# A change to a kernel

A Trainium2 kernel in raw Bass. Each change is traced through the code before it is run; then its result is given, and at the end why.

## The inputs

From the reference program:

~~~python
kernel_name = 'mk_seq_preln_d2_jaxref_r8_7f4aa4'
~~~

The reference program's inputs, by name, type and shape:

~~~text
L0_attn_inputs: float32 [2, 1024, 128]
L0_attn_W_qkv: float32 [128, 4096]
L0_attn_W_out: float32 [2048, 128]
L0_ffn_w_gate: int32 [384, 128]
L0_ffn_w_up: int32 [384, 128]
L0_ffn_w_down: int32 [128, 384]
L1_attn_Wq: float32 [128, 1024]
L1_attn_Wk: float32 [128, 1024]
L1_attn_Wv: float32 [128, 1024]
L1_attn_Wo: float32 [1024, 128]
L1_attn_bo: float32 [128]
L1_ffn_gate_w: float32 [8, 128]
L1_ffn_w1: float32 [8, 128, 128]
L1_ffn_b1: float32 [8, 128]
L1_ffn_w2: float32 [8, 128, 128]
L1_ffn_b2: float32 [8, 128]
~~~

## The kernel

This version passes the check below. Parts that the changes do not touch are left out, as marked.

~~~python
import numpy as np
import concourse.bass as bass
from concourse import mybir
from contextlib import ExitStack
F32 = mybir.dt.float32
F32R = mybir.dt.float32r
I32 = mybir.dt.int32
ALU = mybir.AluOpType
ACT = mybir.ActivationFunctionType
AX = mybir.AxisListType
P = 128
C = 128
BATCH = 2
SEQ = 1024
TOK = BATCH * SEQ
NT = TOK // P
QT = SEQ // P
D = 64
KVH = 16
FH = 384
E = 8
LAG = 3
WARM = 46
KEEP = 12
CAP = int(1.25 * TOK / E)
EPS = 1e-5
MASKED = -1e34
LANES = 4
def alibi_slopes(n):
    base = 2.0 ** (-2.0 ** (-(np.log2(n) - 3)))
    return (base ** np.arange(1, n + 1, dtype=np.float32)).astype(np.float32)
class Core:
    def __init__(self, nc, ctx):
        self.nc = nc
        def sb(name, shape, dt=F32):
            return ctx.enter_context(nc.sbuf_tensor(name, shape, dt))
        def ps(name, cols):
            return ctx.enter_context(nc.psum_tensor(name, [P, cols], F32))
# ... lines 39 to 47 left out
def wait(eng, sem, value):
    if isinstance(value, int) and value <= 0:
        return
    eng.wait_ge(sem, value)
class Norm:
    def __init__(self, core, ctx):
        nc = core.nc
        self.core = core
        def sb(n, shape, dt=F32):
            return ctx.enter_context(nc.sbuf_tensor(f"norm_{n}", shape, dt))
        def sem(n):
            return ctx.enter_context(nc.semaphore(f"norm_{n}"))
        self.xn = [sb(f"xn{k}", [P, LANES, C]) for k in range(3)]
        self.square_of = sb("square_of", [P, LANES, C])
        self.sum, self.neg_mean, self.squares = sb("sum", [P, NT]), sb("neg_mean", [P, NT]), sb("squares", [P, NT])
        self.var, self.std = sb("var", [P, NT]), sb("std", [P, NT])
        self.rstd, self.tmp = sb("rstd", [P, NT]), sb("tmp", [P, NT])
        self.xh = sb("xh", [P, TOK], F32R)
        self.xl = sb("xl", [P, TOK], F32R)
        self.last_out = [None, None]
        self.first_use = sb("first_use", [1, 1])
        self.dve_done = sem("dve_done")
# ... lines 70 to 79 left out
    def cols(self, G):
        return slice(G % 4 * LANES, (G % 4 + 1) * LANES)
    def bank(self, G):
        if G // 4 % 2 == 0 or G % 4 == 3:
            return self.core.TP[G % 2][:]
        if G % 4 == 0:
            return self.core.S[0][:, 0:512]
        return self.core.ring[(self.last_out[G // 8] + G % 4) % 3][:]
    def then(self, dve, ins):
        self.steps_done += 1
        ins.then_inc(self.dve_done, 1)
        dve.wait_ge(self.dve_done, self.steps_done)
    def stats(self, dve, G):
        nc, s = self.core.nc, self.cols(G)
        self.then(dve, nc.vector.reduce_sum(self.sum[:, s], self.core.x[:, s, :], axis=AX.X))
        nc.vector.tensor_scalar(self.neg_mean[:, s], self.sum[:, s], -1.0 / C, None, ALU.mult)\
            .then_inc(self.mean_ready, 1)
    def variance(self, dve, G):
        s = self.cols(G)
        dve.wait_ge(self.squared, G + 1)
        self.core.nc.vector.tensor_scalar(self.var[:, s], self.squares[:, s], 1.0 / C, EPS, ALU.mult, ALU.add)\
            .then_inc(self.var_ready, 1)
    def scale(self, dve, G):
        nc, s = self.core.nc, self.cols(G)
        dve.wait_ge(self.std_ready, G + 1)
        self.then(dve, nc.vector.reciprocal(self.rstd[:, s], self.std[:, s]))
        self.then(dve, nc.vector.tensor_tensor(self.tmp[:, s], self.rstd[:, s], self.rstd[:, s], ALU.mult))
        self.then(dve, nc.vector.tensor_tensor(self.tmp[:, s], self.tmp[:, s], self.var[:, s], ALU.mult))
        self.then(dve, nc.vector.tensor_scalar(self.tmp[:, s], self.tmp[:, s], -0.5, 1.5, ALU.mult, ALU.add))
        nc.vector.tensor_tensor(self.rstd[:, s], self.rstd[:, s], self.tmp[:, s], ALU.mult).then_inc(self.scaled, 1)
    def apply(self, eng, G):
        s = self.cols(G)
        eng.wait_ge(self.scaled, G + 1)
        wait(eng, self.turned, G - 2)
        for n, t in enumerate(range(s.start, s.stop)):
            tile = eng.tensor_scalar(self.xn[G % 3][:, n, :], self.core.x[:, t, :], self.neg_mean[:, t:t + 1],
                                     self.rstd[:, t:t + 1], ALU.add, ALU.mult)
        tile.then_inc(self.xn_ready, 1)
    def rest(self, dve, G):
        g = slice(G % 4 * 512, (G % 4 + 1) * 512)
        dve.wait_ge(self.rounded, G + 1)
        self.core.nc.vector.tensor_tensor(self.xl[:, g], self.bank(G), self.xh[:, g].bitcast(F32), ALU.subtract)\
            .then_inc(self.split, 1)
    def square(self, act, G, tiles=range(LANES)):
        act.wait_ge(self.mean_ready, G + 1)
        for n in tiles:
            t = G % 4 * LANES + n
            tile = self.core.nc.scalar.activation(self.square_of[:, n, :], self.core.x[:, t, :], ACT.Square,
                                                  bias=self.neg_mean[:, t:t + 1], accum_out=self.squares[:, t:t + 1])
        if n == LANES - 1:
            tile.then_inc(self.squared, 1)
    def root(self, act, G):
        s = self.cols(G)
        act.wait_ge(self.var_ready, G + 1)
        self.core.nc.scalar.activation(self.std[:, s], self.var[:, s], ACT.Sqrt).then_inc(self.std_ready, 1)
    def round(self, act, G):
        g = slice(G % 4 * 512, (G % 4 + 1) * 512)
        act.wait_ge(self.turned, G + 1)
        out = self.xT[:, g] if G // 4 == 3 else self.xh[:, g]
        self.core.nc.scalar.activation(out, self.bank(G), ACT.Copy).then_inc(self.rounded, 1)
    def turn(self, pe, G):
        pe.wait_ge(self.xn_ready, G + 1)
        if G == 15:
            pe.wait_ge(self.rounded, G)
        elif G // 4 % 2 == 0:
            wait(pe, self.split, G - 1)
        elif G == 7:
            pe.wait_ge(self.split, G)
        for n in range(LANES):
            last = self.core.nc.tensor.transpose(self.bank(G)[:, n * P:(n + 1) * P], self.xn[G % 3][:, n, :],
                                                 self.core.ident[:])
        last.then_inc(self.turned, 1)
class AttentionMemory:
    def __init__(self, core, ctx):
        def sb(n, shape, dt=F32):
            return ctx.enter_context(core.nc.sbuf_tensor(f"att_{n}", shape, dt))
        self.V = sb("V", [P, NT, KVH * D])
        self.rel = sb("rel", [P, SEQ])
        self.raw = [sb(f"raw{k}", [P, 2, P]) for k in range(2)]
        self.w_hi = [sb(f"w_hi{k}", [P, 2, P], F32R) for k in range(2)]
        self.w_lo = [sb(f"w_lo{k}", [P, 2, P], F32R) for k in range(2)]
        self.w_o = [sb(f"w_o{k}", [P, C]) for k in range(2)]
class Attention:
    def __init__(self, core, ctx, name, memory, norm, group, nq, w_q, w_k, w_out, slopes, ffn):
        nc = core.nc
        self.core, self.nq, self.name = core, nq, name
        self.norm, self.group, self.ffn = norm, group, ffn
# ... lines 167 to 169 left out
        self.w_q, self.w_k, self.w_out, self.slopes = w_q, w_k, w_out, slopes
        self.alibi = slopes is not None
        self.pairs = nq * KVH // 2
        self.units = BATCH * self.pairs
        self.n = self.units * QT
        def sem(n):
            return ctx.enter_context(nc.semaphore(f"{name}_{n}"))
# ... lines 177 to 196 left out
    def loop_memory(self, ctx):
        nc, name = self.core.nc, self.name
        def sb(n, shape, dt=F32):
            return ctx.enter_context(nc.sbuf_tensor(f"{name}_{n}", shape, dt))
        self.Qh0, self.Ql0 = ([sb(f"{n}{k}", [P, 512], F32R) for k in range(2)] for n in ("Qh0", "Ql0"))
        self.Kh0, self.Kl0 = ([sb(f"{n}{k}", [P, 512], F32R) for k in range(2)] for n in ("Kh0", "Kl0"))
        self.Qh1, self.Ql1 = (sb(n, [P, 512], F32R) for n in ("Qh1", "Ql1"))
        self.Kh1, self.Kl1 = (sb(n, [P, 512], F32R) for n in ("Kh1", "Kl1"))
        self.prob = [[sb(f"prob{h}{i}", [P, SEQ]) for i in range(4)] for h in range(2)]
        self.neg_max = sb("neg_max", [P, 2, 4])
        self.row_sum = sb("row_sum", [P, 2, 4])
        self.recip = sb("recip", [P, 2, 4])
        self.PT = [sb(f"PT{g}", [P, 2, 4 * (g + 1), 512]) for g in range(2)]
        self.o_sb = [sb(f"o_sb{i}", [P, 512]) for i in range(2)]
    def projected(self, s):
        u, t = (s + 6) // QT, s % QT
        if t not in (0, 2) or not 0 <= u < self.units:
            return ()
        return ((u, 2), (u, 3)) if t == 0 else ((u, 0), (u, 1))
    def split_count(self, u, m):
        return 4 * u + m
    def split_of(self, u, m):
        if m == 0:
            return self.Kh0[u % 2], self.Kl0[u % 2]
        if m == 1:
            return self.Qh0[u % 2], self.Ql0[u % 2]
        return (self.Kh1, self.Kl1) if m == 2 else (self.Qh1, self.Ql1)
    def chunks(self, e):
        return range(1 if e % QT < 4 else 2) if 0 <= e < self.n else range(0)
    def values_due(self, s):
        e = s - LAG - 4
        q, part = e // 4, e % 4
        if not 0 <= q < self.n // 4 or (q % 2 == 0 and part % 2):
            return None, ()
        return q, (range(0, 2), range(2, 3), range(3, 5), range(5, 8))[part] if q % 2 else (part, part + 1)
    def outed(self, s):
        for late in (7, 9):
            q = (s - LAG - late) // 4
            if 0 <= q < self.n // 4 and s == 4 * q + LAG + late and late == (9 if q % 2 else 7):
                return q
        return None
    def steps(self):
        return range(self.n + LAG + 7)
    def count_ring(self):
        self.fill, self.emptied, self.at, self.before, self.ring_fills = {}, [], [], [], []
        done = {"act": 0, "dve": 0}
        def add(key, engine, spare=None):
            r = self.fill[key] = len(self.emptied)
            done[engine] += 1
            self.emptied.append((engine, done[engine]))
            n = len(self.ring_fills)
            self.at.append(self.core.ring[n % 3][:] if spare is None else spare)
            self.before.append(self.ring_fills[n - 3] if spare is None and n >= 3 else None)
            if spare is None:
                self.ring_fills.append(r)
        for s in self.steps():
            e = s - LAG
            for c in self.chunks(e):
                add(("turn", e, c, 0), "act")
                add(("turn", e, c, 1), "dve", self.spare(s) if c == 1 else None)
            if (q := self.outed(s)) is not None:
                add(("out", q), "dve")
    def spare(self, s):
        return self.core.S[(1, 0, 1)[s % QT]][:, 512:1024] if s % QT < 3 else None
    def bank(self, r):
        return self.at[r]
    def wait_emptied(self, eng, r):
        engine, count = self.emptied[r]
        wait(eng, self.act_moved if engine == "act" else self.dve_moved, count)
    def wait_free(self, pe, r):
        if self.before[r] is not None:
            self.wait_emptied(pe, self.before[r])
    def last_turn(self, e, half):
        return self.fill["turn", e, self.chunks(e)[-1], half]
    def load(self, sp, p):
        raw, loaded = self.raw[p % 2], self.raw_loaded[p % 2]
        sp.dma_start(raw[:, 0, :], self.w_q[:, p * P:(p + 1) * P]).then_inc(loaded, 16)
        if self.nq == 2:
            for twice in range(2):
                sp.dma_start(raw[:, 1, twice * D:(twice + 1) * D], self.w_k[:, p * D:(p + 1) * D]).then_inc(loaded, 16)
        else:
            for half in range(2):
                sp.dma_start(raw[:, 1, half * D:(half + 1) * D],
                             self.w_k[:, (2 * p + half) * D:(2 * p + half + 1) * D]).then_inc(loaded, 16)
    def load_first(self, sp):
        self.load(sp, 0)
        self.load(sp, 1)
        self.load_out(sp, 0)
        self.load_out(sp, 1)
    def load_out(self, sp, p):
        sp.dma_start(self.w_o[p % 2][:], self.w_out[p * P:(p + 1) * P, :]).then_inc(self.w_o_loaded[p % 2], 16)
    def sync(self, sp):
        for p in range(2, self.pairs):
            sp.wait_ge(self.w_ready, p - 1)
            self.load(sp, p)
            sp.wait_ge(self.filled, self.fill["out", 2 * BATCH * (p - 2) + 3] + 1)
            self.load_out(sp, p)
# ... lines 294 to 308 left out
    def gpsimd(self, pool):
        nc = self.core.nc
        def norm(e):
            nk = (e % QT + 1) * P
            wait(pool, self.recip_done, e + 1)
            for h in range(2):
                p = self.prob[h][e % 4][:, 0:nk]
                nc.gpsimd.tensor_scalar(p, p, self.recip[:, h, e % 4:e % 4 + 1], 0.0, ALU.mult, ALU.add)\
                    .then_inc(self.normed, 1)
        if self.ffn is not None:
            self.ffn.cast(pool)
        for e in range(self.n):
            p = (e + 14) // (BATCH * QT)
            if e % (BATCH * QT) == 2 and 2 <= p < self.pairs:
                self.pool_weights(pool, p)
            norm(e)
        for g in range(3):
            self.norm.apply(pool, self.group + g)
    def distances(self, pool, ready, count):
        nc = self.core.nc
        if self.alibi:
            nc.gpsimd.iota(self.rel[:], pattern=[[8, SEQ]], base=-8 * (SEQ - P), channel_multiplier=-8,
                           allow_small_or_imprecise_dtypes=True).then_inc(ready, 1)
        else:
            nc.gpsimd.memset(self.rel[:], 0.0).then_inc(ready, 1)
        pool.wait_ge(ready, count + 1)
        nc.gpsimd.affine_select(out=self.rel[:], in_=self.rel[:], compare_op=ALU.is_ge, fill=MASKED,
                                base=SEQ - P, pattern=[[-1, SEQ]], channel_multiplier=1).then_inc(ready, 1)
    def tensor(self, pe):
        nc, core, n = self.core.nc, self.core, self.n
        def project(u, m):
            p, b, k = u // BATCH, u % BATCH, (u // BATCH) % 2
            part, half = 1 - m % 2, m // 2
            tok = slice(b * SEQ + half * 512, b * SEQ + (half + 1) * 512)
            if m == 0:
                wait(pe, self.w_ready, p + 1)
            if half == 0:
                wait(pe, self.split_lo, self.split_count(u, m) - 2 + 1)
            elif u > 0:
                wait(pe, self.maxed, 2 * (QT * u - 1) + m % 2 + 1)
            else:
                wait(pe, self.split_lo, self.split_count(u, m) - 2 + 1)
            if m != 2:
                e = (QT * (u - 1) - 2, QT * (u - 1) - 1, None, QT * u - 3)[m]
                if e >= 0:
                    self.wait_emptied(pe, self.fill["turn", e, 1, 1])
            out = core.S[m % 2][:, 512:1024]
            nc.tensor.matmul(out, self.w_hi[k][:, part, :], self.xh[:, tok], start=True, stop=False)
            nc.tensor.matmul(out, self.w_lo[k][:, part, :], self.xh[:, tok], start=False, stop=False)
            nc.tensor.matmul(out, self.w_hi[k][:, part, :], self.xl[:, tok], start=False, stop=True)\
                .then_inc(self.projects, 1)
        def scores(s):
            u, t = s // QT, s % QT
            if t % 4 == 0:
                wait(pe, self.split_lo, self.split_count(u, 1 if t == 0 else 3) + 1)
            products = []
            for c in self.chunks(s):
# ... lines 366 to 368 left out
                products += [(c, i, q, k, k0, k1) for i, (q, k) in enumerate(((qh, kh), (qh, kl), (ql, kh)))]
            if t == 4 and u == self.units - 1:
                for e in (s - 6, s - 5):
                    self.wait_emptied(pe, self.fill["turn", e, 1, 1])
            lead = 3 if t >= 5 else 0
            for j in range(len(products) + lead):
                for h in range(2):
                    i = j - lead * h
                    if not 0 <= i < len(products):
                        continue
                    c, part, q, k, k0, k1 = products[i]
                    if part == 0:
                        wait(pe, self.maxed, 2 * (s - 1) + h + 1)
                        if t == 4 and c == 1 and h == 0 and u + 1 < self.units:
                            wait(pe, self.split_lo, self.split_count(u + 1, 1) + 1)
                    rows = slice(h * D, (h + 1) * D)
                    mm = nc.tensor.matmul(core.S[h][:, k0:k1], q[rows, :], k[rows, 0:k1 - k0],
                                          start=(part == 0), stop=(part == 2))
                    if i == len(products) - 1:
                        mm.then_inc(self.scored, 1)
        def wait_spare(s):
            u, t = s // QT, s % QT
            if t == 0:
                wait(pe, self.maxed, 2 * s)
            elif u < self.units:
                wait(pe, self.split_lo, self.split_count(u, 1 + t) + 1)
        def turn(e, c):
            rs = [self.fill["turn", e, c, half] for half in range(2)]
            tiles = range(4 * c, min(4 * c + 4, e % QT + 1))
            for h in range(2):
                wait(pe, self.normed, 2 * e + h + 1)
                for k in tiles:
                    for half in range(2):
                        if h == 0 and k == tiles[0]:
                            self.wait_free(pe, rs[half])
                            if half == 1 and c == 1 and e % QT >= 5:
                                wait_spare(e + LAG)
                        rows, col = slice(half * D, (half + 1) * D), (h * len(tiles) + k - tiles[0]) * D
                        mm = nc.tensor.transpose(self.bank(rs[half])[:, col:col + D],
                                                 self.prob[h][e % 4][rows, k * P:(k + 1) * P], core.ident[rows, rows])
                        if h == 1 and k == tiles[-1]:
                            mm.then_inc(self.filled, 1)
        def values(q, k):
            u, g = q // 2, q % 2
            p, b = u // BATCH, u % BATCH
            if k == 0:
                for half in range(2):
                    self.wait_emptied(pe, self.last_turn(4 * q + 3, half))
                wait(pe, self.o_copied, q)
                if q == 0 and self.ffn is not None:
                    wait(pe, self.ffn.copied, 3)
            lo = max(0, k - 4 * g) * P
            for h in range(2):
                j = p if self.nq == 2 else 2 * p + h
                mm = nc.tensor.matmul(core.O[h * D:(h + 1) * D, lo:512], self.V[:, b * QT + k, j * D:(j + 1) * D],
                                      self.PT[g][:, h, k, lo:512], start=(k == 0), stop=(k == 4 * g + 3))
            if k == 4 * g + 3:
                mm.then_inc(self.valued, 1)
        def out(q):
            p = q // 2 // BATCH
            wait(pe, self.o_copied, q + 1)
            if q % 4 == 0:
                wait(pe, self.w_o_loaded[p % 2], 16 * (p // 2 + 1))
            r = self.fill["out", q]
            self.wait_free(pe, r)
            for k in range(4):
                mm = nc.tensor.matmul(self.bank(r)[:, k * C:(k + 1) * C], self.o_sb[q % 2][:, k * P:(k + 1) * P],
                                      self.w_o[p % 2][:], start=True, stop=True)
            mm.then_inc(self.filled, 1)
        for m in range(2):
            project(0, m)
        for s in self.steps():
            e = s - LAG
            turns = self.chunks(e)
            if 0 in turns:
                turn(e, 0)
            if s < n:
                scores(s)
            if 1 in turns:
                turn(e, 1)
            for pj in self.projected(s)[:1]:
                project(*pj)
            if (q := self.outed(s)) is not None:
                out(q)
            for pj in self.projected(s)[1:]:
                project(*pj)
            q, tiles = self.values_due(s)
            for k in tiles:
                values(q, k)
            if self.ffn is not None and 3 <= s <= 5:
                self.ffn.turn(pe, s - 3)
            if s == n + 6:
                self.norm.turn(pe, self.group)
        last = self.ring_fills.index(self.fill["out", n // 4 - 1])
        for g in (1, 2):
            self.wait_emptied(pe, self.ring_fills[last + g - 3])
            self.norm.turn(pe, self.group + g)
    def scalar(self, act):
        nc, core, n = self.core.nc, self.core, self.n
        def project(u, m):
            wait(act, self.projects, self.split_count(u, m) + 1)
            nc.scalar.activation(self.split_of(u, m)[0][:], core.S[m % 2][:, 512:1024], ACT.Copy)\
                .then_inc(self.split_hi, 1)
        def exp(e, h):
            nk = (e % QT + 1) * P
            wait(act, self.maxed, 2 * e + h + 1)
            if e >= 4:
                wait(act, self.recip_done, e - 3)
            p = self.prob[h][e % 4]
            nc.scalar.activation(p[:, 0:nk], p[:, 0:nk], ACT.Exp, bias=self.neg_max[:, h, e % 4:e % 4 + 1], scale=-1.0,
                                 accum_out=self.row_sum[:, h, e % 4:e % 4 + 1]).then_inc(self.exped, 1)
        def move(e, c):
            t, r = e % QT, self.fill["turn", e, c, 0]
            nk, q0 = min(4, t + 1 - 4 * c), (t % 4) * P
            wait(act, self.filled, r + 1)
            if t % 4 == 0:
                wait(act, self.valued, e // 4 - 1)
            nc.scalar.activation(self.PT[t // 4][:, :, 4 * c:4 * c + nk, q0:q0 + D],
                                 self.bank(r)[:, 0:2 * nk * D].rearrange("p (h k q) -> p h k q", h=2, q=D), ACT.Copy)\
                .then_inc(self.act_moved, 1)
        for m in range(2):
            project(0, m)
        for s in self.steps():
            turns = self.chunks(s - LAG)
            if 0 in turns:
                move(s - LAG, 0)
            if 0 <= s - 1 < n:
                exp(s - 1, 1)
            for pj in self.projected(s - 1)[1:]:
                project(*pj)
            if 1 in turns:
                move(s - LAG, 1)
            if s < n:
                exp(s, 0)
            for pj in self.projected(s)[:1]:
                project(*pj)
            q, tiles = self.values_due(s)
            if q is not None and tiles[-1] == 4 * (q % 2) + 3:
                wait(act, self.valued, q + 1)
                if q >= 2:
                    wait(act, self.filled, self.fill["out", q - 2] + 1)
                nc.scalar.activation(self.o_sb[q % 2][:], core.O[:], ACT.Copy).then_inc(self.o_copied, 1)
            if self.ffn is not None and 3 <= s <= 5:
                self.ffn.copy(act, s - 3)
            self.norm_scalar(act, s - n)
    def norm_scalar(self, act, late):
        norm, G = self.norm, self.group
        if -4 <= late < 0:
            norm.square(act, G, range(late + 4, late + 5))
        if late == 1:
            norm.square(act, G + 1, range(0, 2))
        if late == 2:
            norm.square(act, G + 1, range(2, LANES))
            norm.root(act, G)
            norm.root(act, G + 1)
            norm.square(act, G + 2)
            norm.root(act, G + 2)
        if late == 6:
            norm.round(act, G)
            if self.ffn is not None:
                self.core.nc.scalar.activation(norm.first_use[:], self.core.ones_row[:, 0:1], ACT.Silu)
    def vector(self, dve):
        nc, core, n = self.core.nc, self.core, self.n
        def project(u, m):
            hi, lo = self.split_of(u, m)
            wait(dve, self.split_hi, self.split_count(u, m) + 1)
            nc.vector.tensor_tensor(lo[:], core.S[m % 2][:, 512:1024], hi[:].bitcast(F32), ALU.subtract)\
                .then_inc(self.split_lo, 1)
        def most(s, h):
            t, p = s % QT, s // (BATCH * QT)
            nk = (t + 1) * P
            wait(dve, self.scored, 2 * s + h + 1)
            if s >= 4:
                wait(dve, self.filled, self.last_turn(s - 4, 1) + 1)
            if s >= 4:
                wait(dve, self.exped, 2 * (s - 4) + h + 1)
            slope = float(self.slopes[2 * p + h]) if self.alibi else 1.0
            nc.vector.tensor_tensor_reduce(
                out=self.prob[h][s % 4][:, 0:nk], in0=core.S[h][:, 0:nk], in1=self.rel[:, SEQ - nk:SEQ],
                scale=-slope / 8, scalar=3e38, op0=ALU.add, op1=ALU.min,
                accum_out=self.neg_max[:, h, s % 4:s % 4 + 1]).then_inc(self.maxed, 1)
        def move(e, c):
            t, r = e % QT, self.fill["turn", e, c, 1]
            nk, q0 = min(4, t + 1 - 4 * c), (t % 4) * P + D
            wait(dve, self.filled, r + 1)
            if t % 4 == 0:
                wait(dve, self.valued, e // 4 - 1)
            nc.vector.tensor_copy(self.PT[t // 4][:, :, 4 * c:4 * c + nk, q0:q0 + D],
                                  self.bank(r)[:, 0:2 * nk * D].rearrange("p (h k q) -> p h k q", h=2, q=D))\
                .then_inc(self.dve_moved, 1)
        def recip(e):
            wait(dve, self.exped, 2 * e + 2)
            if e >= 4:
                wait(dve, self.normed, 2 * (e - 4) + 2)
            i = e % 4
            nc.vector.reciprocal(self.recip[:, :, i:i + 1], self.row_sum[:, :, i:i + 1]).then_inc(self.recip_done, 1)
        def add(q):
            u, g = q // 2, q % 2
            r, i = self.fill["out", q], u % BATCH * QT + 4 * g
            wait(dve, self.filled, r + 1)
            if q >= 4:
                wait(dve, self.dve_moved, self.emptied[self.fill["out", q - 4]][1])
            x = core.x[:, i:i + 4, :]
            nc.vector.tensor_tensor(x, self.bank(r).rearrange("p (n c) -> p n c", c=C), x, ALU.add)\
                .then_inc(self.dve_moved, 1)
        for m in range(2):
            project(0, m)
        for s in self.steps():
            if 0 <= s - 2 < n:
                recip(s - 2)
            for pj in self.projected(s - 1)[:1]:
                project(*pj)
            turns = self.chunks(s - LAG)
            if 0 in turns:
                move(s - LAG, 0)
            if s < n:
                most(s, 0)
                most(s, 1)
            if 1 in turns:
                move(s - LAG, 1)
            if (q := self.outed(s)) is not None:
                add(q)
            for pj in self.projected(s - 1)[1:]:
                project(*pj)
            self.norm_vector(dve, s - n)
    def norm_vector(self, dve, late):
        norm, G = self.norm, self.group
        if late == 0:
            norm.variance(dve, G)
        if late == 2:
            norm.variance(dve, G + 1)
        for g in {-5: (0,), 1: (1,), 2: (2,)}.get(late, ()):
            wait(dve, self.dve_moved, self.emptied[self.fill["out", self.n // 4 - 4 + g]][1])
            norm.stats(dve, G + g)
        if late == 3:
            norm.scale(dve, G)
            norm.scale(dve, G + 1)
            norm.variance(dve, G + 2)
            norm.scale(dve, G + 2)
        if late == 6 and G // 4 < 3:
            norm.rest(dve, G)
class FeedForward:
    NF = FH // P
    SCALE = float(np.float32(1.0 / 127.0))
    def __init__(self, core, ctx, w_gate, w_up, w_down):
        nc = core.nc
        self.core = core
        self.sources = [w_gate.rearrange("(n f) c -> f n c", f=P), w_up.rearrange("(n f) c -> f n c", f=P),
                        w_down.rearrange("c (n f) -> c n f", f=P)]
        self.w_T = [ctx.enter_context(nc.sbuf_tensor(f"ffn_w_T{k}", [P, self.NF, P], F32 if k == 2 else F32R))
                    for k in range(3)]
        self.loaded = ctx.enter_context(nc.semaphore("ffn_loaded"))
        self.plain = ctx.enter_context(nc.semaphore("ffn_plain"))
        self.turned = ctx.enter_context(nc.semaphore("ffn_turned"))
        self.copied = ctx.enter_context(nc.semaphore("ffn_copied"))
    def borrow(self, PT):
        def view(h, k):
            return PT[:, h, k, 0:FH].rearrange("p (n c) -> p n c", c=P)
        self.w_int = [view(0, k).bitcast(I32) for k in range(3)]
        self.w_f = [view(1, k) for k in range(3)]
    def load(self, sp):
        for k in range(3):
            sp.dma_start(self.w_int[k], self.sources[k]).then_inc(self.loaded, 16)
    def cast(self, pool):
        pool.wait_ge(self.loaded, 48)
        for k in range(3):
            self.core.nc.gpsimd.tensor_copy(self.w_f[k], self.w_int[k]).then_inc(self.plain, 1)
    def turn(self, pe, k):
        pe.wait_ge(self.plain, k + 1)
        wait(pe, self.copied, k)
        for n in range(self.NF):
            mm = self.core.nc.tensor.transpose(self.core.O[:, n * P:(n + 1) * P], self.w_f[k][:, n, :],
                                               self.core.ident[:])
        mm.then_inc(self.turned, 1)
    def copy(self, act, k):
        act.wait_ge(self.turned, k + 1)
        self.core.nc.scalar.activation(self.w_T[k][:], self.core.O[:, 0:FH].rearrange("p (n c) -> p n c", c=P),
                                       ACT.Copy).then_inc(self.copied, 1)
class Values:
    def __init__(self, core, ctx, att, w_v):
        nc, name = core.nc, att.name
        self.core, self.att, self.w_v = core, att, w_v
        def sem(n):
            return ctx.enter_context(nc.semaphore(f"{name}_{n}"))
        self.wv = ctx.enter_context(nc.sbuf_tensor(f"{name}_wv", [P, KVH * D], F32))
        self.wvh = ctx.enter_context(nc.sbuf_tensor(f"{name}_wvh", [P, KVH * D], F32R))
        self.wvl = ctx.enter_context(nc.sbuf_tensor(f"{name}_wvl", [P, KVH * D], F32R))
        self.wv_loaded, self.wv_hi, self.wv_lo = sem("wv_loaded"), sem("wv_hi"), sem("wv_lo")
        self.done, self.by_act, self.by_dve = sem("v_done"), sem("v_act"), sem("v_dve")
    def load(self, sp):
        sp.dma_start(self.wv[:], self.w_v).then_inc(self.wv_loaded, 16)
    def split(self, pool):
        nc = self.core.nc
        pool.wait_ge(self.wv_loaded, 16)
        for half in range(2):
            cols = slice(512 * half, 512 * half + 512)
            nc.gpsimd.tensor_copy(self.wvh[:, cols], self.wv[:, cols]).then_inc(self.wv_hi, 1)
            pool.wait_ge(self.wv_hi, half + 1)
            nc.gpsimd.tensor_tensor(self.wvl[:, cols], self.wv[:, cols], self.wvh[:, cols].bitcast(F32), ALU.subtract)\
                .then_inc(self.wv_lo, 1)
    def split_hi(self, act):
        act.wait_ge(self.wv_loaded, 16)
        for half in range(2):
            cols = slice(512 * half, 512 * half + 512)
            self.core.nc.scalar.activation(self.wvh[:, cols], self.wv[:, cols], ACT.Copy).then_inc(self.wv_hi, 1)
    def split_lo(self, dve):
        for half in range(2):
            cols = slice(512 * half, 512 * half + 512)
            dve.wait_ge(self.wv_hi, half + 1)
            self.core.nc.vector.tensor_tensor(self.wvl[:, cols], self.wv[:, cols], self.wvh[:, cols].bitcast(F32),
                                              ALU.subtract).then_inc(self.wv_lo, 1)
    def product(self, pe, t):
        nc, att = self.core.nc, self.att
        if t % LANES == 0:
            pe.wait_ge(att.norm.split, att.group - 4 + t // LANES + 1)
        if t >= 2:
            pe.wait_ge(self.by_act, t - 1)
# ... lines 686 to 696 left out
    def act_move(self, act, t):
        act.wait_ge(self.done, t + 1)
        self.core.nc.scalar.activation(self.att.V[:, t, 0:512], self.core.S[t % 2][:, 0:512], ACT.Copy)\
            .then_inc(self.by_act, 1)
    def dve_move(self, dve, t):
        dve.wait_ge(self.done, t + 1)
        self.core.nc.vector.tensor_copy(self.att.V[:, t, 512:1024], self.core.S[t % 2][:, 512:1024])\
            .then_inc(self.by_dve, 1)
def busy(core, times):
    for _ in range(times):
        core.nc.tensor.transpose(core.O[:, 0:P], core.ident[:], core.ident[:])
def begin(core, norm, att, x_in, w_v, gate_w, gwT):
    nc = core.nc
    with ExitStack() as ctx:
        val = Values(core, ctx, att, w_v)
        def sem(n):
            return ctx.enter_context(nc.semaphore(f"begin_{n}"))
# ... lines 714 to 716 left out
        gw = ctx.enter_context(nc.sbuf_tensor("begin_gw", [E, C], F32))
        block = ctx.enter_context(nc.Block())
        @block.sync
        def _(sp):
            for g in range(4):
                if g == 2:
                    val.load(sp)
                sp.dma_start(core.x[:, 4 * g:4 * g + 4, :],
                             x_in[4 * g * P:4 * (g + 1) * P, :].rearrange("(n p) c -> p n c", p=P))\
                    .then_inc(x_loaded[g], 16)
            sp.dma_start(gw[:], gate_w).then_inc(gw_loaded, 16)
            att.load_first(sp)
        @block.gpsimd
        def _(pool):
            nc.gpsimd.memset(core.ident[:], 0.0).then_inc(const_step, 1)
            nc.gpsimd.memset(core.ones_row[:], 1.0).then_inc(const_step, 1)
            pool.wait_ge(const_step, 2)
            nc.gpsimd.affine_select(out=core.ident[:], in_=core.ident[:], compare_op=ALU.not_equal,
                                    fill=1.0, base=0, pattern=[[-1, P]], channel_multiplier=1)\
                .then_inc(const_ready, 1)
            att.distances(pool, const_step, 2)
            norm.apply(pool, 2)
            att.pool_weights(pool, 0)
            norm.apply(pool, 3)
            att.pool_weights(pool, 1)
        @block.vector
        def _(dve):
# ... lines 744 to 746 left out
            norm.stats(dve, 1)
            norm.variance(dve, 0)
            norm.scale(dve, 0)
            norm.apply(dve, 0)
            norm.variance(dve, 1)
            val.split_lo(dve)
            norm.rest(dve, 0)
# ... lines 754 to 761 left out
            norm.stats(dve, 3)
            norm.variance(dve, 2)
            val.dve_move(dve, 2)
            norm.scale(dve, 2)
            for t in (3, 4, 5):
                val.dve_move(dve, t)
            norm.rest(dve, 2)
            norm.variance(dve, 3)
            val.dve_move(dve, 6)
            norm.scale(dve, 3)
# ... lines 772 to 777 left out
        def _(act):
            act.wait_ge(const_step, 2)
            nc.scalar.activation(norm.first_use[:], core.ones_row[:, 0:1], ACT.Sqrt)
            norm.square(act, 0)
            norm.root(act, 0)
            norm.square(act, 1)
            val.split_hi(act)
            norm.round(act, 0)
            norm.root(act, 1)
            act.wait_ge(gw_turned, 1)
            nc.scalar.activation(gwT[:], core.PJ[:, 0:E], ACT.Copy).then_inc(gw_copied, 1)
            norm.square(act, 2)
            val.act_move(act, 0)
            val.act_move(act, 1)
            norm.round(act, 1)
            val.act_move(act, 2)
            norm.root(act, 2)
            norm.square(act, 3)
            for t in (3, 4, 5):
                val.act_move(act, t)
# ... lines 798 to 806 left out
        def _(pe):
            pe.wait_ge(const_ready, 1)
            busy(core, WARM)
            pe.wait_ge(gw_loaded, 16)
            nc.tensor.transpose(core.PJ[:, 0:E], gw[:], core.ident[0:E, 0:E]).then_inc(gw_turned, 1)
            norm.turn(pe, 0)
            for t in range(NT):
                val.product(pe, t)
                if t in (1, 5, 9):
                    norm.turn(pe, 1 + t // 4)
def loop(core, att):
    nc = core.nc
    with ExitStack() as ctx:
        att.loop_memory(ctx)
        if att.ffn is not None:
            att.ffn.borrow(att.PT[1])
        block = ctx.enter_context(nc.Block())
        @block.sync
        def _(sp):
            if att.ffn is not None:
                att.ffn.load(sp)
            att.sync(sp)
        @block.gpsimd
        def _(pool):
            att.gpsimd(pool)
        @block.scalar
        def _(act):
            att.scalar(act)
        @block.vector
        def _(dve):
            att.vector(dve)
        @block.tensor
        def _(pe):
            att.tensor(pe)
def middle(core, norm, ffn, att, w_v, bo):
    nc, NF, SCALE = core.nc, ffn.NF, ffn.SCALE
    with ExitStack() as ctx:
        val = Values(core, ctx, att, w_v)
        def sb(n, shape, dt=F32):
            return ctx.enter_context(nc.sbuf_tensor(f"mid_{n}", shape, dt))
        def sem(n):
            return ctx.enter_context(nc.semaphore(f"mid_{n}"))
# ... lines 849 to 856 left out
        def _(sp):
            val.load(sp)
            att.load_first(sp)
            sp.dma_start(bo_wide[:], bo.rearrange("(a c) -> a c", a=1).broadcast_to([P, C])).then_inc(bo_loaded, 16)
        @block.gpsimd
        def _(pool):
            def add_bo(g):
                x = core.x[:, 4 * g:4 * g + 4, :]
                pool.wait_ge(norm.xn_ready, 8 + g + 1)
                nc.gpsimd.tensor_tensor(x, x, bo_wide[:].unsqueeze(1).broadcast_to([P, LANES, C]), ALU.add)
            att.distances(pool, const_step, 0)
            val.split(pool)
# ... lines 869 to 882 left out
            def hide(c):
                pe.wait_ge(norm.split, 4 + c + 1)
                xh, xl = norm.xh[:, c * 512:(c + 1) * 512], norm.xl[:, c * 512:(c + 1) * 512]
                for f in range(NF):
                    u = c * NF + f
                    for k, (ready, read) in enumerate(((gated, silued), (upped, hidden))):
                        wait(pe, read, u - 1)
                        out = core.S[u % 2][:, 512 * k:512 * k + 512]
                        nc.tensor.matmul(out, ffn.w_T[k][:, f, :], xh, start=True, stop=False)
                        nc.tensor.matmul(out, ffn.w_T[k][:, f, :], xl, start=False, stop=True).then_inc(ready, 1)
            def down(c):
                pe.wait_ge(hidden, NF * (c + 1))
                if c >= 2:
                    pe.wait_ge(added, c - 1)
                for k in range(4):
                    for f in range(NF):
                        mm = nc.tensor.matmul(out_bank[c % 2][:, k * C:(k + 1) * C],
                                              h[c % 2][:, f, k * P:(k + 1) * P], ffn.w_T[2][:, f, :],
                                              start=(f == 0), stop=(f == NF - 1))
                mm.then_inc(downed, 1)
# ... lines 903 to 918 left out
        def _(act):
            def gate(c):
                for u in range(c * NF, (c + 1) * NF):
                    if u in (1, 2):
                        norm.round(act, 4 + u)
                    act.wait_ge(gated, u + 1)
                    if u >= 2:
                        act.wait_ge(hidden, u - 1)
                    nc.scalar.activation(silu[u % 2][:], core.S[u % 2][:, 0:512], ACT.Silu, scale=SCALE)\
                        .then_inc(silued, 1)
            gate(0)
            norm.square(act, 7)
            gate(1)
            gate(2)
            norm.root(act, 7)
            norm.square(act, 8)
            norm.root(act, 8)
            norm.round(act, 7)
            norm.square(act, 9)
            gate(3)
            norm.round(act, 8)
            norm.root(act, 9)
            norm.square(act, 10)
            val.act_move(act, 0)
            val.act_move(act, 1)
            norm.round(act, 9)
            norm.root(act, 10)
            norm.square(act, 11)
            for t in (2, 3, 4, 5):
                val.act_move(act, t)
# ... lines 949 to 956 left out
        def _(dve):
            def multiply(c):
                for f in range(NF):
                    u = c * NF + f
                    if u in (1, 2):
                        norm.rest(dve, 4 + u)
                    dve.wait_ge(silued, u + 1)
                    dve.wait_ge(upped, u + 1)
                    if c >= 2:
                        dve.wait_ge(downed, c - 1)
                    nc.vector.scalar_tensor_tensor(out=h[c % 2][:, f, :], in0=core.S[u % 2][:, 512:1024],
                                                   scalar=SCALE, in1=silu[u % 2][:], op0=ALU.mult,
                                                   op1=ALU.mult).then_inc(hidden, 1)
            def add(c):
                dve.wait_ge(downed, c + 1)
                x = core.x[:, 4 * c:4 * c + 4, :]
                nc.vector.scalar_tensor_tensor(out=x, in0=out_bank[c % 2][:].rearrange("p (n c) -> p n c", c=C),
                                               scalar=SCALE, in1=x, op0=ALU.mult, op1=ALU.add).then_inc(added, 1)
                dve.wait_ge(added, c + 1)
                norm.stats(dve, 8 + c)
            norm.stats(dve, 7)
            multiply(0)
            multiply(1)
            norm.variance(dve, 7)
            add(0)
            multiply(2)
            norm.scale(dve, 7)
            norm.variance(dve, 8)
            norm.scale(dve, 8)
            add(1)
            norm.rest(dve, 7)
            norm.variance(dve, 9)
            multiply(3)
            add(2)
# ... lines 991 to 1008 left out
def mixture(core, norm, gwT, w1, b1, w2, b2, out):
    nc = core.nc
    out_rows = out.rearrange("(n p) c -> p n c", p=P)
    with ExitStack() as ctx:
        xT = norm.xT
        def sb(n, shape, dt=F32):
            return ctx.enter_context(nc.sbuf_tensor(f"moe_{n}", shape, dt))
# ... lines 1016 to 1019 left out
        stored = ctx.enter_context(nc.semaphore("stored"))
        def by_row(ap):
            return ap.unsqueeze(2).broadcast_to([P, NT, E])
        def by_expert(ap):
            return ap.unsqueeze(1).broadcast_to([P, NT, E])
        with ExitStack() as c1:
            def sb1(n, shape, dt=F32):
                return c1.enter_context(nc.sbuf_tensor(f"gate_{n}", shape, dt))
            def sem(n):
                return c1.enter_context(nc.semaphore(f"gate_{n}"))
# ... lines 1030 to 1038 left out
            def _(sp):
                sp.dma_start(out_rows, core.x[:]).then_inc(stored, 16)
            @block.gpsimd
            def _(pool):
                nc.gpsimd.iota(order[:], pattern=[[-1, E]], base=E, channel_multiplier=0,
                               allow_small_or_imprecise_dtypes=True).then_inc(consts, 1)
                nc.gpsimd.memset(ones[:], 1.0).then_inc(consts, 1)
            @block.tensor
            def _(pe):
                def logits(g):
                    pe.wait_ge(norm.rounded, 12 + g + 1)
                    for t in range(g * LANES, (g + 1) * LANES):
                        mm = nc.tensor.matmul(core.S[1][:, t * E:(t + 1) * E], xT[:, t * P:(t + 1) * P],
                                              gwT[:], start=True, stop=True)
                    return mm
# ... lines 1054 to 1064 left out
            def _(act):
                norm.round(act, 13)
                norm.square(act, 15)
                norm.root(act, 15)
                norm.round(act, 14)
                norm.round(act, 15)
                act.wait_ge(shifted, 1)
                nc.scalar.activation(probs[:], left[:], ACT.Exp).then_inc(exped, 1)
# ... lines 1073 to 1079 left out
                def then(ins):
                    n[0] += 1
                    ins.then_inc(dve_done, 1)
                    dve.wait_ge(dve_done, n[0])
# ... lines 1084 to 1106 left out
        def weigh(dve, done):
            dve.wait_ge(stored, 16)
            nc.vector.reduce_sum(total[:], probs[:], AX.X).then_inc(done, 1)
            dve.wait_ge(done, 1)
            nc.vector.reciprocal(total[:], total[:]).then_inc(done, 1)
            nc.vector.tensor_tensor(chosen[:], chosen[:], by_expert(keep[:]), ALU.mult).then_inc(done, 1)
            dve.wait_ge(done, 3)
            nc.vector.tensor_tensor(factor[:], probs[:], by_row(total[:]), ALU.mult).then_inc(done, 1)
            dve.wait_ge(done, 4)
            nc.vector.tensor_tensor(factor[:], factor[:], chosen[:], ALU.mult).then_inc(done, 1)
            dve.wait_ge(done, 5)
        experts(core, xT, factor, any_kept, w1, b1, w2, b2, out_rows, stored, weigh)
def experts(core, xT, factor, any_kept, w1, b1, w2, b2, out_rows, stored, weigh):
    nc = core.nc
    CH = 4
    with ExitStack() as ctx:
        def sb(n, shape, dt=F32):
            return ctx.enter_context(nc.sbuf_tensor(f"exp_{n}", shape, dt))
        def sem(n):
            return ctx.enter_context(nc.semaphore(f"exp_{n}"))
# ... lines 1127 to 1140 left out
                def load(e):
                    wait(sp, downed, e * CH)
                    one = bass.ds(e, 1)
                    sp.dma_start(w[0][:], w1[one, :, :].rearrange("e f c -> (e f) c")).then_inc(loaded, 16)
                    sp.dma_start(w[1][:], w2[one, :, :].rearrange("e g f -> (e g) f")).then_inc(loaded, 16)
                    sp.dma_start(b1_col[:], b1[one, :].rearrange("e f -> f e")).then_inc(loaded, 16)
                    sp.dma_start(b2_row[:], b2[one, :]).then_inc(loaded, 16)
# ... lines 1148 to 1163 left out
                    def down(c):
                        wait(pe, silued, e * CH + (c + 1))
                        wait(pe, added, e * CH + (c - 1))
                        for k in range(4):
                            out = out_bank[c % 2][:, k * P:(k + 1) * P]
                            nc.tensor.matmul(out, h[c % 2][:, k * P:(k + 1) * P], wT[1][:], start=True, stop=False)
                            mm = nc.tensor.matmul(out, core.ones_row[:], b2_row[:], start=False, stop=True)
                        mm.then_inc(downed, 1)
# ... lines 1172 to 1185 left out
                def expert(e):
                    wait(act, turned, e + 1)
                    wait(act, downed, e * CH)
                    for k in range(2):
                        last = nc.scalar.activation(wT[k][:], core.TP[k][:, 0:P], ACT.Copy)
                    last.then_inc(copied, 1)
                    for c in range(CH):
                        wait(act, upped, e * CH + (c + 1))
                        wait(act, downed, e * CH + (c - 1))
                        nc.scalar.activation(h[c % 2][:], core.S[c % 2][:, 0:512], ACT.Silu, bias=b1_col[:, 0:1])\
                            .then_inc(silued, 1)
# ... lines 1197 to 1204 left out
                def expert(e):
                    for c in range(CH):
                        wait(dve, downed, e * CH + (c + 1))
                        wait(dve, added, e * CH + c)
                        for k in range(4):
                            t = 4 * c + k
                            last = nc.vector.scalar_tensor_tensor(
                                out=core.x[:, t, :], in0=out_bank[c % 2][:, k * P:(k + 1) * P],
                                scalar=factor[:, t, bass.ds(e, 1)], in1=core.x[:, t, :], op0=ALU.mult, op1=ALU.add)
                        last.then_inc(added, 1)
# ... lines 1215 to 1217 left out
def program(nc, inputs, out):
    with ExitStack() as ctx:
        core = Core(nc, ctx)
        a = inputs
        norm = Norm(core, ctx)
        memory = AttentionMemory(core, ctx)
        gwT = ctx.enter_context(nc.sbuf_tensor("gwT", [C, E], F32))
        norm.xT = memory.V[:, 0:2, :].rearrange("p n c -> p (n c)")
# ... lines 1226 to 1239 left out
_INS = ['L0_attn_inputs', 'L0_attn_W_qkv', 'L0_attn_W_out', 'L0_ffn_w_gate', 'L0_ffn_w_up', 'L0_ffn_w_down',
        'L1_attn_Wq', 'L1_attn_Wk', 'L1_attn_Wv', 'L1_attn_Wo', 'L1_attn_bo',
        'L1_ffn_gate_w', 'L1_ffn_w1', 'L1_ffn_b1', 'L1_ffn_w2', 'L1_ffn_b2']
def kernel(**inputs):
# ... lines 1244 to 1248 left out
    for name in _INS:
        a = np.ascontiguousarray(inputs[name])
        arrays[name] = a
        aps[name] = nc.dram_tensor(name, a.shape, mybir.dt.from_np(a.dtype), kind="ExternalInput").ap()
    out = nc.dram_tensor("out", (BATCH, SEQ, C), F32, kind="ExternalOutput").ap()
# ... lines 1254 to 1257 left out
~~~

## The check

Each version is built for the chip and then run in the instruction-level simulator with its race detector on. The run must end, and the outputs must be finite and agree with the reference within bounds. A version can fail by a data race, a semaphore race, a deadlock, NaN or inf, wrong values, a read of memory that it has not written, or a refusal by the build. The simulator fills memory that was never written with NaN and refuses most reads of bytes that still belong to an earlier tile. The race detector takes semaphore waits and drains, with what follows from them, as order. Queue order serves between TensorE's matmuls and transposes, except in the row-tile case below; on another engine it does not order a compute instruction's write after an earlier compute instruction's read, whatever the distance. It also counts as data races, when nothing orders them, two engines on one PSUM bank and 32-partition quadrant, reads included; two matmuls from different row tiles of one tiling mode into one bank and quadrant; and two Pool instructions in which different Q7 cores both read or both write the same 16 partitions, the cores being counted from each operand's start partition. A wait on an engine's compute instruction covers its earlier compute instructions. Most reads of SBUF or PSUM bytes last written under another tensor's name are refused, padding included.

## Change 1, to the kernel above

~~~diff
--- before.py
+++ after.py
@@ -226,15 +226,14 @@
     def values_due(self, s):
         e = s - LAG - 4
         q, part = e // 4, e % 4
-        if not 0 <= q < self.n // 4 or (q % 2 == 0 and part % 2):
+        if not 0 <= q < self.n // 4:
             return None, ()
-        return q, (range(0, 2), range(2, 3), range(3, 5), range(5, 8))[part] if q % 2 else (part, part + 1)
+        if q % 2:
+            return q, (range(0, 2), range(2, 3), range(3, 5), range(5, 8))[part]
+        return (None, ()) if part in (1, 2) else (q, (0, 1) if part == 0 else (2, 3))
     def outed(self, s):
-        for late in (7, 9):
-            q = (s - LAG - late) // 4
-            if 0 <= q < self.n // 4 and s == 4 * q + LAG + late and late == (9 if q % 2 else 7):
-                return q
-        return None
+        u, late = divmod(s - LAG - 5, QT)
+        return (2 * u - 2, 2 * u - 1) if late == 0 and 1 <= u <= self.units else ()
     def steps(self):
         return range(self.n + LAG + 7)
     def count_ring(self):
@@ -254,7 +253,7 @@
             for c in self.chunks(e):
                 add(("turn", e, c, 0), "act")
                 add(("turn", e, c, 1), "dve", self.spare(s) if c == 1 else None)
-            if (q := self.outed(s)) is not None:
+            for q in self.outed(s):
                 add(("out", q), "dve")
     def spare(self, s):
         return self.core.S[(1, 0, 1)[s % QT]][:, 512:1024] if s % QT < 3 else None
@@ -448,7 +447,7 @@
                 turn(e, 1)
             for pj in self.projected(s)[:1]:
                 project(*pj)
-            if (q := self.outed(s)) is not None:
+            for q in self.outed(s):
                 out(q)
             for pj in self.projected(s)[1:]:
                 project(*pj)
@@ -586,7 +585,7 @@
                 most(s, 1)
             if 1 in turns:
                 move(s - LAG, 1)
-            if (q := self.outed(s)) is not None:
+            for q in self.outed(s):
                 add(q)
             for pj in self.projected(s - 1)[1:]:
                 project(*pj)
~~~

### Trace

1. Hunks, in order.
 - `values_due`: even quarters q now run tiles (0, 1) at part 0 and tiles (2, 3) at part 3 instead of part 2. Odd quarters keep their tiles. Touches `core.O`, `PT[0]`, `valued`, `o_copied`, `o_sb[0]`.
 - `outed`: returns a tuple, both quarters of one unit in one step. Touches the place of every "out" fill.
 - `count_ring`: loops over the tuple. Touches `fill`, `emptied`, `at`, `before`, `ring_fills`.
 - `tensor`: PE runs `out(q)` for both. Touches ring banks, `filled`, `o_sb`, `w_o`.
 - `vector`: DVE runs `add(q)` for both. Touches `core.x`, `dve_moved`.

2. New step numbers. In `values_due`, e = s - 7. For q = 2v: part 0 is s = 8v+7 and part 3 is s = 8v+10. For q = 2v+1 the steps are 8v+11 to 8v+14. In `outed`, `divmod(s - LAG - 5, QT)` is divmod(s-8, 8), so late is 0 at s = 8u+8. With v = u-1, unit v's outs 2v and 2v+1 both come at s = 8v+16. First: v=0, s=16. Middle: v=1, s=24, outs 2 and 3. Last: v = units-1, s = n+8, and `range(self.n + LAG + 7)` ends at n+9, so every out is issued. Before the change, even q came at 4q+10 = 8v+10 and odd q at 4q+12 = 8v+16. Only the even outs move, six steps later.

3. Does `core.O` get overwritten before ScalarE copies it? The even quarter's copy condition is `tiles[-1] == 4 * (q % 2) + 3`, and with tiles (2, 3) that is true at s = 8v+10. PE starts `values(2v+1, 0)` at 8v+11 behind `wait(pe, self.o_copied, q)`, value 2v+1, which needs exactly the even copy. Closed by that wait.

4. Is `PT[0]` rewritten while the later tiles are still read? The next unit's writes for t = 0 fall at s = 8(v+1)+3 = 8v+11. Both movers wait `self.valued` for e//4-1 = 2(v+1)-1 = 2v+1, the count after quarter 2v has been finished on PE at 8v+10. PE reaches that without needing those writes, so there is neither a race nor a cycle here.

5. Does `o_sb[0]` survive until the later out? It is filled at 8v+10 and read at 8v+16. The next fill is at 8(v+1)+10 = 8v+18, and ScalarE first waits `filled` for `self.fill["out", q - 2] + 1`, that is out(2v), issued by PE at 8v+16. Ordered. `o_sb[1]` is filled at 8v+14, read at 8v+16 and filled next at 8v+22 behind the same kind of wait.

6. Ring banks for two outs in one step. At s = 8v+16 the turn is for e with t = 5: ring fills are (c0, half 0), (c0, half 1), (c1, half 0), while (c1, half 1) takes the spare in S[1]. The first out reuses the bank of (c0, half 0) and waits `act_moved`. The second reuses that of (c0, half 1) and waits `dve_moved`. ScalarE moves c0 first in its step, and DVE moves c0 before `most`. Neither needs an out of this step. The counts agree because `count_ring` adds the outs after the turns, as DVE does with `add` after `move(s - LAG, 1)`. The step closes.

7. Weights. `sync` waits for `fill["out", 4(p-2)+3]`, an odd quarter, whose step 16(p-2)+24 is unchanged. All four outs of a pair precede it, so `w_o[p % 2]` is not overwritten early. The PE wait at q % 4 == 0 needs a load for pair p gated on pair p-2's outs, which come earlier in PE order.

8. Who else names an out by a fixed step? `norm_vector`, which the diff leaves as it was. Its table is `{-5: (0,), 1: (1,), 2: (2,)}` on late = s - n, and each entry does `wait(dve, self.dve_moved, self.emptied[self.fill["out", self.n // 4 - 4 + g]][1])` before `norm.stats`. Since n = 8·units, n//4 - 4 = 2(units-2), an even quarter with v = units-2. Its old step was 8(units-2)+10 = n-6, one step before the wait at n-5. Its new step is 8(units-2)+16 = n.

9. Can the wait at s = n-5 be met? The count it asks for is the DVE ordinal recorded by `add(("out", q), "dve")` in `count_ring` at step n. It is larger than the number of all DVE fills emptied through step n-5: the turns of steps n-4 to n and the out itself still lie ahead. Who increments `dve_moved`? Only `move` and `add` in `vector`, both on DVE's own queue, both later in that queue than this wait. For size: n-4 alone has t = 4 for s, so e = n-7 with e % 8 = 1 and chunks {0}, one more DVE move; the missing increments are several. `wait` skips only integers at or below 0, and this is a positive int. DVE therefore waits on increments behind its own wait.

10. Could some left-out line supply them? Parts of `tensor`, `scores` and `__init__` are left out, but `norm_vector`, `vector` and `count_ring` are printed in full. An extra increment elsewhere would break the counts that every `wait_emptied` relies on. Nothing printed supplies one. With DVE stopped, PE stops at a wait on `maxed` or `dve_moved`, ScalarE stops at `maxed`, and the `tensor_tensor_reduce` instructions of steps n-4 to n-1 never issue.

11. The other table entries. Late 1 needs out n//4-3, at step n (v = units-2, odd), which precedes n+1. Late 2 needs out n//4-2, v = units-1, now at n+8 instead of n+2, so that wait is also behind itself. PE's `norm.turn` at n+6 needs `xn_ready` of the same group, which follows from stats. The late-2 wait is a second instance of the same fault.

12. Is another failure met sooner? The first block is unchanged, and steps 3 to 7 found the earlier loop steps ordered. The Trainium skill's overview page says each engine has its own instruction stream and synchronizes only through semaphores, so nothing lets a later DVE instruction pass the blocked wait. The stop is certain on every schedule, in the first attention loop at DVE step n-5. The forecast is a hang.

Verdict before the run: it deadlocks (chance of passing: 2 in 100).

### Result

The version deadlocked.

~~~text
DeadlockException: Deadlock detected!
simulate(): machine quiescent with 19 timeline(s) still parked — deadlock:
  core 0 I-1479: parked on SemWait { wait: SyncWait { sync_type: semaphore, id: 132, ant_name: Some("a0_recip_done"), wait_mode: sem_ge_imm, wait_value: Some(251), wait_reg: None }, receive_overhead_ns: 35 }
  core 0 I-19571: parked on SemWait { wait: SyncWait { sync_type: semaphore, id: 133, ant_name: Some("a0_normed"), wait_mode: sem_ge_imm, wait_value: Some(501), wait_reg: None }, receive_overhead_ns: 12 }
  core 0 I-19882: parked on SemWait { wait: SyncWait { sync_type: semaphore, id: 97, ant_name: Some("barrier_Pool_Activation_PE_DVE_SP_release"), wait_mode: sem_ge_imm, wait_value: Some(1), wait_reg: None }, receive_overhead_ns: 0 }
  core 0 I-4303: parked on SemWait { wait: SyncWait { sync_type: semaphore, id: 125, ant_name: Some("a0_maxed"), wait_mode: sem_ge_imm, wait_value: Some(505), wait_reg: None }, receive_overhead_ns: 4 }
[cut]
~~~

## Trying a fix

Trace steps 8, 9 and 11 found it. With n = 256, DVE's `norm_vector` wait at step 251 precedes `recip(250)`, so Pool lacks `a0_recip_done` 251; PE's `turn(250, 0)` lacks `a0_normed` 501; ScalarE's `exp(252, 0)` lacks `a0_maxed` 505. DVE's line is cut. Statistics, squares and dependents must follow the moved outs.

~~~diff
--- before.py
+++ after.py
@@ -513,12 +513,11 @@
     def norm_scalar(self, act, late):
         norm, G = self.norm, self.group
-        if -4 <= late < 0:
-            norm.square(act, G, range(late + 4, late + 5))
         if late == 1:
-            norm.square(act, G + 1, range(0, 2))
+            norm.square(act, G)
         if late == 2:
-            norm.square(act, G + 1, range(2, LANES))
             norm.root(act, G)
+            norm.square(act, G + 1)
             norm.root(act, G + 1)
+        if late == 8:
             norm.square(act, G + 2)
             norm.root(act, G + 2)
@@ -593,9 +592,9 @@
     def norm_vector(self, dve, late):
         norm, G = self.norm, self.group
-        if late == 0:
+        if late == 1:
             norm.variance(dve, G)
         if late == 2:
             norm.variance(dve, G + 1)
-        for g in {-5: (0,), 1: (1,), 2: (2,)}.get(late, ()):
+        for g in {0: (0, 1), 8: (2,)}.get(late, ()):
             wait(dve, self.dve_moved, self.emptied[self.fill["out", self.n // 4 - 4 + g]][1])
             norm.stats(dve, G + g)
@@ -603,4 +602,5 @@
             norm.scale(dve, G)
             norm.scale(dve, G + 1)
+        if late == 8:
             norm.variance(dve, G + 2)
             norm.scale(dve, G + 2)
~~~

At n, both adds precede statistics for G and G+1; at n+8, both precede G+2. Squares, variances, roots and scales then follow in dependency order, before PE's turn at n+6 and the two after its loop. Each root separates successive writes of `square_of`. The ring's final order is unchanged. The main risks are a left-out schedule tied to an out, or a race that the deadlock hid, so a pass is likely. Chance of passing: 87 in 100.

The patched version passed the check.

The run confirms that the moved order completes and passes the check; the patched version was not run on a chip. The patch cures the fault and keeps both outs of a unit in one step. It gives up the overlap of the first group's squares with steps n-4 to n-1, and it puts the statistics, squares, variance, root and scale of G+2 at step n+8. The three hunks were tested only together, so none is proven alone.

## Why change 1 failed

The rule comes from the code: an in-order stream must not wait on its own later increment, and `dve_moved` is raised only by `move` and `add` on DVE's queue. The passing kernel was protected by that out's old time, n-6, one step before the wait. The Trainium skill's page on hangs lists unsatisfiable semaphore waits as a cause, so a chip would hang too (not run).

The trace in hindsight. The forecast was right, and steps 8 and 9 decided it.

Step 10 is false in "PE stops at a wait on `maxed` or `dve_moved`": PE stands at a wait on `normed` in `turn(250, 0)` at step 253, which comes before `scores(253)`. Its "ScalarE stops at `maxed`" fits the message.

Step 6 is false for the last trip in "At s = 8v+16 the turn is for e with t = 5": at s = n+8, e = n+5 and `chunks` is empty.

Step 11's second fault, out n//4-2 awaited at n+2 but issued at n+8, is gone in the patched version: the out and the wait both stand at n+8, the wait behind the add.

The result settles step 10's doubt about left-out lines: nothing there supplied the increments.

To carry over. When a change moves an instruction to a later step of a software-pipelined loop, find every wait on its recorded count, also in functions that the diff leaves alone, and check that none now stands ahead of what the increment needs: earlier on the queue that makes it, or on another queue before something that queue waits for.
